# A change to a kernel

A Trainium2 kernel in raw Bass. Each change is traced through the code before it is run; then its result is given, and at the end why.

## The inputs

From the reference program:

~~~python
kernel_name = 'mk_flamingo_gated_d1_seqx_r8_75d11d'
~~~

The reference program's inputs, by name, type and shape:

~~~text
x: float32 [4, 512, 128]
ctx_1024: float32 [4, 77, 128]
mask_BxS2_bk0: bool [4, 77]
g_xattn: float32 [1]
g_ffn: float32 [1]
L0_xattn_W_Q: float32 [128, 128]
L0_xattn_b_Q: float32 [128]
L0_xattn_W_K: float32 [128, 128]
L0_xattn_b_K: float32 [128]
L0_xattn_W_V: float32 [128, 128]
L0_xattn_b_V: float32 [128]
L0_xattn_W_O: float32 [128, 128]
L0_xattn_b_O: float32 [128]
L0_ffn_Wr: float32 [128, 8]
L0_ffn_Wg: float32 [8, 128, 64]
L0_ffn_Wu: float32 [8, 128, 64]
L0_ffn_Wd: float32 [8, 64, 128]
L0_ffn_Sg: float32 [128, 128]
L0_ffn_Su: float32 [128, 128]
L0_ffn_Sd: float32 [128, 128]
L0_ffn_expert_bias: float32 [8]
~~~

## The kernel

This version passes the check below. Parts that the changes do not touch are left out, as marked.

~~~python
from contextlib import ExitStack
import concourse.bass as bass
from concourse import mybir
F32 = mybir.dt.float32
F32R = mybir.dt.float32r
U8 = mybir.dt.uint8
ALU = mybir.AluOpType
ACT = mybir.ActivationFunctionType
AX = mybir.AxisListType
P = 128
B = 4
S = 512
D = 128
NT = S // P
H = 16
DH = D // H
LK = 77
G = 4
HG = H // G
GR = HG * DH
TERMS = 3
KR = TERMS * GR
MR = 2 * HG
GK = HG * LK
HALF = 2 * GK
NC = 5
CH = 2 * NC
GS = 436
E = 8
FE = 64
EC = E * FE // P
FC = EC + 1
EPS = 1e-5
QB = 3
PR = 4
HR = 4
# ... lines 37 to 42 stand in the diff
def kx_parts(half, c):
    parts = []
    if P * c < GK:
        parts.append((2 * half, 2 * half * GS + P * c))
    if P * c + chunk_rows(c) > GK:
# ... lines 48 to 70 stand in the diff
            return stack.enter_context(nc.sbuf_tensor(name, shape, dt))
        def ps(name):
            return stack.enter_context(nc.psum_tensor(name, [P, 512], F32))
        def sem(name):
            return stack.enter_context(nc.semaphore(name))
# ... lines 76 to 85 stand in the diff
        WD = sb("WD", [P, FC, D])
        ID = sb("ID", [P, P])
        NEG_HALF = sb("NEG_HALF", [P, NT]); EULER = sb("EULER", [P, NT])
        RANK = sb("RANK", [P, E])
        WKX = sb("WKX", [D, G, TERMS, GR])
        WOG = sb("WOG", [D, D])
        BVB = sb("BVB", [D, P])
        BIAS = sb("BIAS", [P, D])
        SEL = sb("SEL", [LK, 3, LK], F32R)
# ... lines 95 to 107 stand in the diff
        CT = sb("CT", [D, B, 2, LK])
        ST1 = sb("ST1", [P, B, NT, 6]); MV1 = sb("MV1", [P, B, NT, 2])
        VE1 = sb("VE1", [P, B, NT]); RS1 = sb("RS1", [P, B, NT])
        XN = sb("XN", [P, 2, NT, D]); XNT = sb("XNT", [D, 2, S])
        QH = sb("QH", [D, 2, S], F32R); QL = sb("QL", [D, 2, S], F32R)
        QX = sb("QX", [KR + MR, QB, G, S], F32R)
        KF = sb("KF", [KR, 2, G, LK]); KS = sb("KS", [KR, 2, G, LK], F32R)
        KX = sb("KX", [KR + MR, QB, G * GS], F32R)
        VF = sb("VF", [LK, 2, 2, D // 2])
        VRH = sb("VRH", [LK, 2, 4, D // 2], F32R); VRL = sb("VRL", [LK, 2, 2, D // 2], F32R)
        VBD = sb("VBD", [P, QB, NC, 2, P])
        MX = sb("MX", [P, B, NT, H])
        MHL = sb("MHL", [P, B, NT, G, 2, HG], F32R)
        MT = sb("MT", [2 * H, 2, S], F32R)
        PROB = sb("PROB", [P, PR, S])
        LD = sb("LD", [P, S]); RD = sb("RD", [P, S])
        AT = sb("AT", [D, S])
        ST2 = sb("ST2", [P, B, NT, 6]); MV2 = sb("MV2", [P, B, NT, 2])
# ... lines 126 to 131 stand in the diff
        DM = sb("DM", [P, B, NT]); EX = sb("EX", [P, B, NT]); SM = sb("SM", [P, B, NT])
        W1 = sb("W1", [P, B, NT]); W2 = sb("W2", [P, B, NT])
        RA = sb("RA", [P, B, NT, E]); RB = sb("RB", [P, B, NT, E]); RW = sb("RW", [P, B, NT, E])
        RHL = sb("RHL", [P, B, NT, 2, E], F32R)
        RWT = sb("RWT", [2 * E, B, S], F32R)
        AR = sb("AR", [P, 2, S])
        SL, HID, OUT = XNT, PROB, XN
        dring = [ps("dring0"), ps("dring1")]
        sring = [ps("sring0"), ps("sring1")]
        acc = [ps("acc0"), ps("acc1")]
# ... lines 142 to 149 stand in the diff
        pool_step = sem("pool_step")
        const_ready = sem("const_ready")
        xb_ready = sem("xb_ready"); rs1_ready = sem("rs1_ready"); rs2_ready = sem("rs2_ready")
        ex_ready = sem("ex_ready"); wffn_ready = sem("wffn_ready")
        dve = sem("dve")
        prep = sem("prep")
        var1_ready = sem("var1_ready"); xn_ready = sem("xn_ready"); ql_ready = sem("ql_ready")
        ct_ready = sem("ct_ready"); ks_ready = sem("ks_ready"); vr_ready = sem("vr_ready")
        vbd_ready = sem("vbd_ready"); mhl_ready = sem("mhl_ready");
        bias_ready = sem("bias_ready")
        drained = sem("drained")
        at_ready = sem("at_ready"); x1_ready = sem("x1_ready"); var2_ready = sem("var2_ready")
# ... lines 162 to 167 stand in the diff
        x2h_ready = sem("x2h_ready"); rwt_ready = sem("rwt_ready"); silu_ready = sem("silu_ready")
        filled = sem("filled")
        t1_done = sem("t1_done"); q_done = sem("q_done"); bo_done = sem("bo_done")
# ... lines 171 to 178 stand in the diff
        def col(ap):
            return ap.rearrange("(p o) -> p o", o=1)
        def on_all(ap, n):
            return ap.rearrange("(o k) -> o k", o=1).to_broadcast([n, ap.shape[0]])
# ... lines 183 to 197 stand in the diff
                        sp.dma_start(QX[GR * term:GR * term + GR, b % QB, g, :].bitcast(F32),
                                     src[rows, b % 2, :].bitcast(F32)).then_inc(d_q[b], 16)
            def send_max(b):
                if b >= QB:
                    sp.wait_ge(s_done, CH * (b - QB + 1))
                sp.wait_ge(drained, DRAIN[("mt", b)] + 1)
# ... lines 204 to 214 stand in the diff
            sp.dma_start(WGU[:, 1, EC * P:], s_u).then_inc(d_ffn, 16)
            sp.dma_start(WD[:, 0:EC, :], w_d.rearrange("(c e) f d -> (e f) c d", c=EC)).then_inc(d_ffn, 16)
            sp.dma_start(WD[:, EC, :], s_d).then_inc(d_ffn, 16)
            sp.dma_start(WR[:], w_r).then_inc(d_ffn, 16)
# ... lines 219 to 229 left out
        def _(pool):
            steps = [0]
            def step(ins):
                steps[0] += 1
                ins.then_inc(pool_step, 1)
                pool.wait_ge(pool_step, steps[0])
            step(pool.memset(ID[:], 0.0))
            pool.affine_select(out=ID[:], in_=ID[:], compare_op=ALU.not_equal, fill=1.0, base=0,
# ... lines 238 to 261 stand in the diff
                    step(last)
            last.then_inc(const_ready, 1)
            def residual_bias(b):
                pool.wait_ge(d_x[b], 16)
                pool.wait_ge(bias_ready, 1)
                pool.tensor_tensor(XR[:, b], X[:, b], BIAS[:].unsqueeze(1).to_broadcast([P, NT, D]), ALU.add).then_inc(xb_ready, 1)
            residual_bias(0)
            pool.wait_ge(var1_ready, 3)
            rstd(MV1, VE1, RS1, 2, rs1_ready)
            pool.wait_ge(d_ffn, 16 * 7)
            pool.tensor_copy(WGUH[:], WGU[:]).then_inc(wffn_ready, 1)
            pool.tensor_copy(WRX[:, 0], WR[:]).then_inc(wffn_ready, 1)
            pool.wait_ge(wffn_ready, 2)
            pool.tensor_tensor(WRX[:, 1], WR[:], WRX[:, 0].bitcast(F32), ALU.subtract).then_inc(wffn_ready, 1)
            pool.wait_ge(var1_ready, 4)
            rstd(MV1, VE1, RS1, 3, rs1_ready)
            pool.tensor_tensor(WGUL[:], WGU[:], WGUH[:].bitcast(F32), ALU.subtract).then_inc(wffn_ready, 1)
            pool.wait_ge(tanh_ready, 1)
            pool.tensor_scalar(WDG[:], WD[:], TG[:, 1:2], None, ALU.mult).then_inc(wffn_ready, 1)
            for b in range(B):
                if b + 1 < B:
                    residual_bias(b + 1)
                pool.wait_ge(var2_ready, b + 1)
                rstd(MV2, VE2, RS2, b, rs2_ready)
                pool.wait_ge(dm_ready, b + 1)
# ... lines 287 to 312 stand in the diff
                               MI[KR:KR + MR, :].unsqueeze(1).unsqueeze(3).to_broadcast([MR, G, HG, LK]),
                               ACT.Copy).then_inc(ind_ready, 1)
            def kx(b):
                act.wait_ge(ks_ready, b + 1)
                if b >= QB:
                    act.wait_ge(s_done, CH * (b - QB + 1))
                for h in range(HG):
                    act.activation(KX[0:KR, b % QB].rearrange("p (g c) -> p g c", g=G)[:, :, LK * h:LK * h + LK],
                                   KS[:, b % 2].bitcast(F32), ACT.Copy, scale=MK[:, h:h + 1]).then_inc(kx_ready, 1)
            def exp(b, i):
                n = CH * b + i
                rows = chunk_rows(i % NC)
# ... lines 325 to 328 left out
            def inverse(b, half):
# ... lines 330 to 332 left out
                act.activation(LD[num], acc[n % 2][den, :], ACT.Ln).then_inc(ln_ready, 1)
# ... lines 334 to 337 left out
            def x2h(b):
                act.wait_ge(t2_done, b + 1)
                act.activation(X2H[:, b], post[:], ACT.Copy).then_inc(x2h_ready, 1)
            def rwt(b):
# ... lines 342 to 356 stand in the diff
                        exp(b, i)
                    if i == 0 and b >= 1:
                        inverse(b - 1, 1)
                    if i == 0 and b + 2 < B:
# ... lines 361 to 380 left out
        def _(v):
            steps = [0]
            def step(ins):
                steps[0] += 1
                ins.then_inc(dve, 1)
                v.wait_ge(dve, steps[0])
            def mark(ins):
                steps[0] += 1
                ins.then_inc(dve, 1)
                return steps[0]
            def stats(src, st, mv, b, ready):
# ... lines 392 to 394 left out
                for t in range(NT):
                    last = v.bn_aggr(mv[:, b, t], st[:, b, t])
                    if t < NT - 1:
                        mark(last)
                last.then_inc(ready, 1)
            def ln1_stats(b):
                v.wait_ge(d_x[b], 16)
                stats(X, ST1, MV1, b, var1_ready)
            def ln1_apply(b):
                v.wait_ge(rs1_ready, b + 1)
                if b >= 2:
                    v.wait_ge(t1_done, b - 1)
                for t in range(NT):
# ... lines 408 to 418 stand in the diff
            def keys_k(b):
                bank = full(("k", b))
                v.tensor_tensor(KF[:, b % 2], bank[0:KR, 0:GK].rearrange("p (g k) -> p g k", g=G),
                                BK[:].unsqueeze(2).to_broadcast([KR, G, LK]), ALU.add).then_inc(drained, 1)
                v.wait_ge(drained, DRAIN[("k", b)] + 1)
                if b >= 2:
                    v.wait_ge(kx_ready, HG * (b - 1))
                step(v.tensor_copy(KS[:, b % 2], KF[:, b % 2]))
                lo = slice(GR, 2 * GR)
                v.tensor_tensor(KS[lo, b % 2], KF[lo, b % 2], KS[lo, b % 2].bitcast(F32), ALU.subtract).then_inc(ks_ready, 1)
            def keys_v(b):
                bank = full(("v", b))
                v.tensor_scalar(VF[:, b % 2], bank[0:LK, 0:D].rearrange("p (a c) -> p a c", a=2), VE[:, b:b + 1], None, ALU.mult).then_inc(drained, 1)
                v.wait_ge(drained, DRAIN[("v", b)] + 1)
                if b >= 2:
                    v.wait_ge(filled, DRAIN[("vr", b - 2, 2)] + 1)
                mark(v.tensor_copy(VRH[:, b % 2, 0:4:3], VF[:, b % 2]))
                step(v.tensor_copy(VRH[:, b % 2, 1:3], VE[:, b:b + 1].unsqueeze(2).to_broadcast([LK, 2, D // 2])))
                v.tensor_tensor(VRL[:, b % 2], VF[:, b % 2], VRH[:, b % 2, 0:4:3].bitcast(F32), ALU.subtract).then_inc(vr_ready, 1)
            def keys_vr(b, i):
                bank = full(("vr", b, i))
                first, last = 2 * i, min(2 * i + 2, NC)
# ... lines 441 to 446 left out
            def maximum(b, n):
                bank = full(("mx", b, n))
                h0, h1 = MAXJ[n % 3]
                v.tensor_reduce(MX[:, b, n // 3, h0:h1], bank[:, 0:(h1 - h0) * LK].rearrange("p (h k) -> p h k", k=LK), AX.X, ALU.max).then_inc(drained, 1)
            def split_max(b):
                v.wait_ge(drained, DRAIN[("mx", b, 3 * NT - 1)] + 1)
                mx = MX[:, b].rearrange("p t (g r) -> p (t g) r", g=G)
                hl = MHL[:, b].rearrange("p t g m r -> p (t g) m r")
                step(v.tensor_scalar(hl[:, :, 0, :], mx, -1.0, None, ALU.mult))
                v.scalar_tensor_tensor(hl[:, :, 1, :], mx, -1.0, hl[:, :, 0, :].bitcast(F32), ALU.mult, ALU.subtract).then_inc(mhl_ready, 1)
            def max_rows(b):
                bank = full(("mt", b))
                if b >= 2:
                    v.wait_ge(d_m[b - 2], 16 * G)
                v.tensor_copy(MT[:, b % 2], bank[0:2 * H, :]).then_inc(drained, 1)
            def normalise(b, half):
                n = 2 * b + half
                num = slice(0, 64) if half == 0 else slice(64, P)
                v.wait_ge(rd_ready, n + 1)
                if b >= 1:
                    v.wait_ge(o_done, b)
                v.tensor_tensor(AT[num], acc[n % 2][num, :], RD[num], ALU.mult).then_inc(at_ready, 1)
            def residual(b):
                v.wait_ge(o_done, b + 1)
                v.wait_ge(xb_ready, b + 1)
                v.tensor_tensor(XR[:, b].rearrange("p t d -> p (t d)"), post[:], XR[:, b].rearrange("p t d -> p (t d)"), ALU.add).then_inc(x1_ready, 1)
# ... lines 473 to 505 left out
            def route_weights(b):
# ... lines 507 to 512 left out
                step(v.tensor_tensor(RW[:, b], RA[:, b], RB[:, b], ALU.add))
                step(v.tensor_copy(RHL[:, b, :, 0], RW[:, b]))
                v.tensor_tensor(RHL[:, b, :, 1], RW[:, b], RHL[:, b, :, 0].bitcast(F32), ALU.subtract).then_inc(rhl_ready, 1)
            def finish_rows(b):
                v.wait_ge(y_done, b + 1)
                if b >= 2:
# ... lines 519 to 561 stand in the diff
            v.wait_ge(tanh_ready, 1)
# ... lines 563 to 579 stand in the diff
                        for n in max_steps(i):
                            maximum(b + 1, n)
                    if i == 1 and b >= 1:
                        normalise(b - 1, 1)
                    if i == 2 and b + 2 < B:
                        ql(b + 2)
# ... lines 586 to 642 left out
        def _(pe):
            def drained_bank(use):
                n = DRAIN[use]
                if n >= 2:
                    pe.wait_ge(drained, n - 1)
# ... lines 648 to 668 stand in the diff
                last.then_inc(filled, 1)
            def keys_v(b):
                bank = drained_bank(("v", b))
                pe.matmul(bank[0:LK, 0:D], CT[:, b, 1], WV[:], start=True, stop=True).then_inc(filled, 1)
            def keys_vr(b, i):
                bank = drained_bank(("vr", b, i))
                pe.wait_ge(vr_ready, b + 1)
                sel = SEL[:].rearrange("p a k -> p (a k)")
                for c in range(2 * i, min(2 * i + 2, NC)):
                    at = P * c % LK
                    both = bank[:, 2 * P * (c - 2 * i):2 * P * (c - 2 * i + 1)]
                    pe.matmul(both, sel[:, at:at + P], VRH[:, b % 2].rearrange("p a n -> p (a n)"), start=True, stop=False)
                    last = pe.matmul(both.rearrange("p (q n) -> p q n", q=4)[:, 0:4:3], sel[:, at:at + P], VRL[:, b % 2],
                                     start=False, stop=True)
                last.then_inc(filled, 1)
            def maximum(b, n):
                bank = drained_bank(("mx", b, n))
                t = n // 3
                h0, h1 = MAXJ[n % 3]
                h = h0
                while h < h1:
                    g, end = h // HG, min(h1, (h // HG + 1) * HG)
                    at = GS * g + LK * (h - HG * g)
                    last = pe.matmul(bank[:, LK * (h - h0):LK * (end - h0)], QX[0:KR, b % QB, g, P * t:P * t + P],
                                     KX[0:KR, b % QB, at:at + LK * (end - h)], start=True, stop=True)
                    h = end
                last.then_inc(filled, 1)
            def max_rows(b):
                bank = drained_bank(("mt", b))
                pe.wait_ge(mhl_ready, b + 1)
                for t in range(NT):
                    last = pe.transpose(bank[0:2 * H, P * t:P * t + P], MHL[:, b, t].rearrange("p g m r -> p (g m r)").bitcast(F32), ID[:])
                last.then_inc(filled, 1)
            def scores(b, i):
                n = CH * b + i
                half, c = i // NC, i % NC
                rows = chunk_rows(c)
# ... lines 706 to 714 stand in the diff
                half, c = i // NC, i % NC
                rows = chunk_rows(c)
                if c == 0 and 2 * b + half >= 2:
                    pe.wait_ge(at_ready, 2 * b + half - 1)
                pe.wait_ge(exp_ready, n + 1)
                last = pe.matmul(acc[(2 * b + half) % 2][:], VBD[0:rows, b % QB, c, half], PROB[0:rows, n % PR],
                                 start=(c == 0), stop=(c == NC - 1))
                last.then_inc(pv_done, 1)
            def project(b):
# ... lines 724 to 726 left out
                for t in range(NT):
                    last = pe.matmul(post[:, D * t:D * t + D], AT[:, P * t:P * t + P], WOG[:], start=True, stop=True)
                last.then_inc(o_done, 1)
            def t2(b):
                pe.wait_ge(xn2_ready, NT * (b + 1))
                for t in range(NT):
                    last = pe.transpose(post[:, P * t:P * t + P], XN2[:, t], ID[:])
                last.then_inc(t2_done, 1)
            def logits(b):
# ... lines 736 to 738 left out
                for t in range(NT):
                    toks = slice(P * t, P * t + P)
                    at = 2 * E * t
# ... lines 742 to 773 left out
            def down(n):
                b, k = n // FC, n % FC
                c = CHUNK_ORDER[k]
                bank = (pre, post)[b % 2]
# ... lines 778 to 783 left out
                    pe.wait_ge(out_ready, b - 1)
                for t in range(NT):
                    last = pe.matmul(bank[:, D * t:D * t + D], HID[:, n % HR, P * t:P * t + P], WDG[:, c],
# ... lines 787 to 822 stand in the diff
                    if b + 1 < B:
                        if i == 0:
                            pe.wait_ge(kx_ready, HG * (b + 2))
                            pe.wait_ge(d_q[b + 1], 16 * TERMS * G)
                        for n in max_steps(i):
                            maximum(b + 1, n)
# ... lines 829 to 866 left out
def kernel(**inputs):
# ... lines 868 to 870 left out
    names = ["x", "ctx_1024", "mask_BxS2_bk0", "g_xattn", "g_ffn",
             "L0_xattn_W_Q", "L0_xattn_b_Q", "L0_xattn_W_K", "L0_xattn_b_K", "L0_xattn_W_V", "L0_xattn_b_V",
             "L0_xattn_W_O", "L0_xattn_b_O", "L0_ffn_Wr", "L0_ffn_Wg", "L0_ffn_Wu", "L0_ffn_Wd",
             "L0_ffn_Sg", "L0_ffn_Su", "L0_ffn_Sd", "L0_ffn_expert_bias"]
    nc = bacc.Bacc("TRN2", target_bir_lowering=False, num_devices=1)
    arrays, args = {}, []
    for name in names:
# ... lines 878 to 885 stand in the diff
~~~

## The check

Each version is built for the chip and then run in the instruction-level simulator with its race detector on. The run must end, and the outputs must be finite and agree with the reference within bounds. A version can fail by a data race, a semaphore race, a deadlock, NaN or inf, wrong values, a read of memory that it has not written, or a refusal by the build. The simulator fills memory that was never written with NaN and refuses most reads of bytes that still belong to an earlier tile.

## Change 1, to the kernel above

~~~diff
--- before.py
+++ after.py
@@ -37,6 +37,7 @@
 LAG = 2
 LAST_ROUTE = 10
 MAX_STEPS = [2, 2, 2, 2, 1, 1, 2]
+EARLY_MAX = 4
 MAXJ = [(0, 6), (6, 12), (12, 16)]
 def chunk_rows(c):
     return min(P, HALF - P * c)
@@ -48,23 +49,24 @@
         parts.append((2 * half + 1, 2 * half * GS + P + P * c))
     return parts
 def drain_order():
-    def keys(b):
-        return [("k", b), ("v", b)] + [("vr", b, i) for i in range(3)]
-    def maxima(b):
-        return [("mx", b, i) for i in range(3 * NT)] + [("mt", b)]
-    order = [("ct", b) for b in range(B)] + keys(0) + keys(1) + maxima(0)
+    def repeats(b):
+        return [("vr", b, i) for i in range(3)]
+    def maxima(b, steps=range(3 * NT)):
+        return [("mx", b, n) for n in steps]
+    order = ([("k", 0), ("v", 0)] + maxima(0, range(EARLY_MAX)) + repeats(0) + maxima(0, range(EARLY_MAX, 3 * NT))
+             + [("k", 1), ("mt", 0), ("v", 1)] + repeats(1))
     for b in range(B):
         if b + 1 < B:
-            order += maxima(b + 1)
+            order += maxima(b + 1) + [("mt", b + 1)]
         if b + 2 < B:
-            order += keys(b + 2)
+            order += [("k", b + 2), ("v", b + 2)] + repeats(b + 2)
     ups = [("up", n) for n in range(FC * B)]
     return order + ups[:LAST_ROUTE] + [("rt",)] + ups[LAST_ROUTE:]
 def max_steps(i):
     return range(sum(MAX_STEPS[:i]), sum(MAX_STEPS[:i + 1]))
 DRAIN = {use: n for n, use in enumerate(drain_order())}
 CHUNK_ORDER = [FC - 1] + list(range(EC))
-def build(nc, x, ctx, mask, g_att, g_ffn, w_q, b_q, w_k, b_k, w_v, b_v, w_o, b_o,
+def build(nc, x, ctx, mask, mask_t, g_att, g_ffn, w_q, b_q, b_qx, w_k, b_k, w_v, b_v, w_o, b_o,
           w_r, w_g, w_u, w_d, s_g, s_u, s_d, e_bias, out):
     with ExitStack() as stack:
         def sb(name, shape, dt=F32):
@@ -76,10 +78,10 @@
         X = sb("X", [P, B, NT, D])
         XR = sb("XR", [P, B, NT, D])
         CTX = sb("CTX", [LK, B, D])
-        MASK8 = sb("MASK8", [LK, B, LK], U8)
+        MASK8 = sb("MASK8", [LK, B, LK], U8); MASKT = sb("MASKT", [LK, B], U8)
         WQ = sb("WQ", [D, D]); WK = sb("WK", [D, D]); WV = sb("WV", [D, D]); WO = sb("WO", [D, D])
         BQ = sb("BQ", [D, 1]); BV = sb("BV", [D, 1]); BO = sb("BO", [P, D])
-        BK = sb("BK", [KR, G])
+        BK = sb("BK", [KR, G]); BQX = sb("BQX", [KR, G])
         GATES = sb("GATES", [P, 2]); TG = sb("TG", [P, 2])
         WR = sb("WR", [D, E]); EB = sb("EB", [P, E])
         WGU = sb("WGU", [D, 2, FC * P])
@@ -95,13 +97,13 @@
         BD = sb("BD", [P, NC, H // 2, DH])
         MK = sb("MK", [KR, HG])
         MI = sb("MI", [P, HG])
+        MIH = sb("MIH", [2 * H, H])
         SELE0 = sb("SELE0", [2 * E, E])
         SELE = sb("SELE", [2 * E, E, FE], F32R)
         WGUH = sb("WGUH", [D, 2, FC * P], F32R); WGUL = sb("WGUL", [D, 2, FC * P], F32R)
         WRX = sb("WRX", [D, 2, E], F32R)
         WDG = sb("WDG", [P, FC, D])
-        INV = sb("INV", [LK, B, LK]); VAL = sb("VAL", [LK, B, LK])
-        MW = sb("MW", [LK, B, LK]); MW2 = sb("MW2", [LK, B, LK])
+        INV = sb("INV", [LK, B, LK]); RV = sb("RV", [LK, B])
         NV = sb("NV", [LK, B]); NV1 = sb("NV1", [LK, B]); RNV = sb("RNV", [LK, B])
         VC = sb("VC", [LK, B]); ALLM = sb("ALLM", [LK, B]); VE = sb("VE", [LK, B])
         AI = sb("AI", [LK, B, 2, LK])
@@ -126,6 +128,8 @@
         VE2 = sb("VE2", [P, B, NT]); RS2 = sb("RS2", [P, B, NT])
         XN2 = sb("XN2", [P, NT, D])
         X2H = sb("X2H", [D, B, S], F32R); X2L = sb("X2L", [D, B, S], F32R)
+        WQX = PROB[:, 0, 0:TERMS * D].rearrange("p (g j r) -> p g j r", g=G, j=TERMS)
+        IND = X2L[0:2 * H].rearrange("p b s -> p (b s)")[:, S:S + H * LK]
         LG = sb("LG", [P, B, NT, E]); LG2 = sb("LG2", [P, B, NT, E])
         EQ = sb("EQ", [P, B, 2, NT, E]); CA = sb("CA", [P, B, 2, NT, E]); OH = sb("OH", [P, B, 2, NT, E])
         M12 = sb("M12", [P, B, 2, NT]); RK = sb("RK", [P, B, 2, NT])
@@ -142,8 +146,9 @@
         pre = ps("pre")
         post = ps("post")
         d_x = [sem(f"d_x{b}") for b in range(B)]
-        d_ctx = sem("d_ctx"); d_att = sem("d_att"); d_ffn = sem("d_ffn")
-        d_wq = sem("d_wq"); d_wk = sem("d_wk"); d_wv = sem("d_wv"); d_gate = sem("d_gate"); d_ql = [sem(f"d_ql{b}") for b in range(B)]
+        d_mask = sem("d_mask"); d_ctx = sem("d_ctx"); d_att = sem("d_att"); d_ffn = sem("d_ffn")
+        d_wq = sem("d_wq"); d_wk = sem("d_wk"); d_wv = sem("d_wv"); d_gate = sem("d_gate"); d_bq = sem("d_bq")
+        d_bk = sem("d_bk")
         d_q = [sem(f"d_q{b}") for b in range(B)]
         d_m = [sem(f"d_m{b}") for b in range(B)]
         d_out = [sem(f"d_out{b}") for b in range(B)]
@@ -162,6 +167,8 @@
         xn2_ready = sem("xn2_ready"); x2l_ready = sem("x2l_ready"); lg_ready = sem("lg_ready")
         dm_ready = sem("dm_ready"); rhl_ready = sem("rhl_ready")
         ar_ready = sem("ar_ready"); out_ready = sem("out_ready")
+        wqx_ready = sem("wqx_ready"); q0h_ready = sem("q0h_ready"); q0l_ready = sem("q0l_ready")
+        ct_done = sem("ct_done"); q0_done = sem("q0_done")
         tanh_ready = sem("tanh_ready"); ind_ready = sem("ind_ready")
         xnt_ready = sem("xnt_ready"); qh_ready = sem("qh_ready"); kx_ready = sem("kx_ready")
         exp_ready = sem("exp_ready"); ln_ready = sem("ln_ready"); rd_ready = sem("rd_ready")
@@ -171,8 +178,9 @@
         s_done = sem("s_done"); pv_done = sem("pv_done");
         o_done = sem("o_done"); t2_done = sem("t2_done"); lg_done = sem("lg_done"); rt_done = sem("rt_done")
         gate_done = sem("gate_done"); rw_done = sem("rw_done"); y_chunk = sem("y_chunk"); y_done = sem("y_done")
-        PREP_WK, PREP_SEL, PREP_MK, PREP_MI, PREP_WO, PREP_BVB, PREP_SELE = range(1, 8)
-        CONST_ID, CONST_PAD, CONST_POW, CONST_BD, CONST_RANK = 1, 2, 3, 4, 5
+        PREP_MK, PREP_MI, PREP_MIH, PREP_SELE0, PREP_SEL, PREP_SELE, PREP_AI, PREP_WO, PREP_BVB = range(1, 10)
+        CONST_ID, CONST_PAD, CONST_BD, CONST_RANK = 1, 2, 4, 5
+        Q0_BANK = [sring[0], sring[1], acc[0], acc[1]]
         block = stack.enter_context(nc.Block())
         def tok(ap, b):
             return ap.rearrange("b (p t) d -> b p t d", t=NT)[b]
@@ -183,15 +191,19 @@
         @block.sync
         def _(sp):
             sp.dma_start(X[:, 0], tok(x, 0)).then_inc(d_x[0], 16)
-            sp.dma_start(MASK8[:], mask.rearrange("(o b) k -> o b k", o=1).to_broadcast([LK, B, LK])).then_inc(d_ctx, 16)
+            sp.dma_start(MASK8[:], mask.rearrange("(o b) k -> o b k", o=1).to_broadcast([LK, B, LK])).then_inc(d_mask, 16)
+            sp.dma_start(MASKT[:], mask_t).then_inc(d_mask, 16)
             sp.dma_start(CTX[:], ctx.rearrange("b k d -> k b d")).then_inc(d_ctx, 16)
             sp.dma_start(X[:, 1], tok(x, 1)).then_inc(d_x[1], 16)
             sp.dma_start(WV[:], w_v).then_inc(d_wv, 16)
+            sp.dma_start(BQ[:], col(b_q)).then_inc(d_wq, 16)
+            sp.dma_start(X[:, 2], tok(x, 2)).then_inc(d_x[2], 16)
+            sp.dma_start(X[:, 3], tok(x, 3)).then_inc(d_x[3], 16)
             def send_q(b):
                 if b >= QB:
                     sp.wait_ge(s_done, CH * (b - QB + 1))
-                sp.wait_ge(qh_ready, b + 1)
-                sp.wait_ge(ql_ready, b + 1)
+                sp.wait_ge(qh_ready, b)
+                sp.wait_ge(ql_ready, b)
                 for g in range(G):
                     rows = slice(GR * g, GR * g + GR)
                     for term, src in enumerate((QH, QH, QL)):
@@ -204,11 +216,7 @@
                 for g in range(G):
                     sp.dma_start(QX[KR:KR + MR, b % QB, g, :].bitcast(F32),
                                  MT[MR * g:MR * g + MR, b % 2, :].bitcast(F32)).then_inc(d_m[b], 16)
-            send_q(0)
-            sp.dma_start(X[:, 2], tok(x, 2)).then_inc(d_x[2], 16)
             send_q(1)
-            sp.dma_start(X[:, 3], tok(x, 3)).then_inc(d_x[3], 16)
-            send_max(0)
             sp.dma_start(WGU[:, 0, 0:EC * P].rearrange("d (e f) -> d e f", e=E), w_g.rearrange("e d f -> d e f")).then_inc(d_ffn, 16)
             sp.dma_start(WGU[:, 1, 0:EC * P].rearrange("d (e f) -> d e f", e=E), w_u.rearrange("e d f -> d e f")).then_inc(d_ffn, 16)
             sp.dma_start(WGU[:, 0, EC * P:], s_g).then_inc(d_ffn, 16)
@@ -238,24 +246,28 @@
                                pattern=[[-1, P]], channel_multiplier=1).then_inc(const_ready, 1)
             step(pool.memset(NEG_HALF[:], -0.5))
             step(pool.memset(EULER[:], 2.718281828459045))
-            pad = KX[:].rearrange("p s (g c) -> p (s g) c", g=G)[:, :, GK:GS]
-            pool.memset(pad.bitcast(F32), 0.0).then_inc(const_ready, 1)
+            for term in range(TERMS):
+                pool.dma_start(BK[GR * term:GR * term + GR, :], b_k).then_inc(d_bk, 16)
             def rstd(mv, ve, rs, b, ready):
                 step(pool.tensor_scalar(ve[:, b], mv[:, b, :, 1], EPS, None, ALU.add))
                 pool.tensor_tensor(rs[:, b], ve[:, b], NEG_HALF[:], ALU.pow).then_inc(ready, 1)
             pool.wait_ge(var1_ready, 1)
             rstd(MV1, VE1, RS1, 0, rs1_ready)
-            pool.dma_start(WO[:], w_o).then_inc(d_att, 16)
-            pool.dma_start(BV[:], col(b_v)).then_inc(d_att, 16)
-            pool.dma_start(BO[:], on_all(b_o, P)).then_inc(d_att, 16)
-            pool.dma_start(EB[:], on_all(e_bias, P)).then_inc(d_att, 16)
+            pad = KX[:].rearrange("p s (g c) -> p (s g) c", g=G)[:, :, GK:GS]
+            pool.memset(pad.bitcast(F32), 0.0).then_inc(const_ready, 1)
+            pool.wait_ge(var1_ready, 2)
+            rstd(MV1, VE1, RS1, 1, rs1_ready)
             step(pool.memset(BD[:], 1.0))
             step(pool.affine_select(out=BD[:], in_=BD[:], compare_op=ALU.is_ge, fill=0.0, base=0,
                                     pattern=[[P, NC], [-LK, H // 2], [0, DH]], channel_multiplier=1))
             pool.affine_select(out=BD[:], in_=BD[:], compare_op=ALU.is_ge, fill=0.0, base=LK - 1,
                                pattern=[[-P, NC], [LK, H // 2], [0, DH]], channel_multiplier=-1).then_inc(const_ready, 2)
-            pool.wait_ge(var1_ready, 2)
-            rstd(MV1, VE1, RS1, 1, rs1_ready)
+            pool.dma_start(GATES[:, 0:1], on_all(g_att, P)).then_inc(d_gate, 16)
+            pool.dma_start(GATES[:, 1:2], on_all(g_ffn, P)).then_inc(d_gate, 16)
+            pool.dma_start(WO[:], w_o).then_inc(d_att, 16)
+            pool.dma_start(BV[:], col(b_v)).then_inc(d_att, 16)
+            pool.dma_start(BO[:], on_all(b_o, P)).then_inc(d_att, 16)
+            pool.dma_start(EB[:], on_all(e_bias, P)).then_inc(d_att, 16)
             for e in range(E):
                 last = pool.memset(RANK[:, e:e + 1], float(E - e))
                 if e < E - 1:
@@ -287,26 +299,35 @@
                 pool.tensor_tensor(EX[:, b], EULER[:], DM[:, b], ALU.pow).then_inc(ex_ready, 1)
         @block.scalar
         def _(act):
-            act.dma_start(GATES[:, 0:1], on_all(g_att, P)).then_inc(d_gate, 16)
-            act.dma_start(GATES[:, 1:2], on_all(g_ffn, P)).then_inc(d_gate, 16)
             act.dma_start(WQ[:], w_q).then_inc(d_wq, 16)
-            act.dma_start(BQ[:], col(b_q)).then_inc(d_wq, 16)
             act.dma_start(WK[:], w_k).then_inc(d_wk, 16)
             for term in range(TERMS):
-                act.dma_start(BK[GR * term:GR * term + GR, :], b_k).then_inc(d_wk, 16)
-            act.wait_ge(d_gate, 32)
-            act.activation(TG[:], GATES[:], ACT.Tanh).then_inc(tanh_ready, 1)
+                act.dma_start(BQX[GR * term:GR * term + GR, :], b_qx).then_inc(d_bq, 16)
             nc.scalar.preload_act_table_set("natural_log_exp_and_others")
+            def repeated(wx, w):
+                return act.activation(wx, w[:].rearrange("p (g r) -> p g r", g=G).unsqueeze(2).to_broadcast([D, G, TERMS, GR]), ACT.Copy)
+            act.wait_ge(d_wq, 16)
+            repeated(WQX, WQ).then_inc(wqx_ready, 1)
+            act.wait_ge(d_wk, 16)
+            repeated(WKX[:], WK).then_inc(wqx_ready, 1)
             def xnt(b):
                 act.wait_ge(t1_done, b + 1)
-                if b >= 2:
-                    act.wait_ge(q_done, b - 1)
+                if b == 2:
+                    act.wait_ge(q0_done, G)
+                if b == 3:
+                    act.wait_ge(q_done, 1)
                 act.activation(XNT[:, b % 2], pre[:], ACT.Copy).then_inc(xnt_ready, 1)
             def qh(b):
-                act.wait_ge(q_done, b + 1)
-                if b >= 2:
+                act.wait_ge(q_done, b)
+                if b >= 3:
                     act.wait_ge(d_q[b - 2], 16 * TERMS * G)
                 act.activation(QH[:, b % 2], pre[:], ACT.Identity, bias=BQ[:]).then_inc(qh_ready, 1)
+            def first_context(pair):
+                act.wait_ge(ct_done, pair + 1)
+                act.activation(CT[:, 2 * pair:2 * pair + 2].rearrange("p b a k -> p (b a k)"), post[:, 0:4 * LK], ACT.Copy).then_inc(ct_ready, 1)
+            def first_queries(g):
+                act.wait_ge(q0_done, g + 1)
+                act.activation(QX[0:KR, 0, g], Q0_BANK[g][0:KR, :], ACT.Identity, bias=BQX[:, g:g + 1]).then_inc(q0h_ready, 1)
             def indicator(s):
                 act.activation(KX[KR:KR + MR, s].rearrange("p (g c) -> p g c", g=G)[:, :, 0:GK]
                                .rearrange("p g (h k) -> p g h k", h=HG),
@@ -342,15 +363,25 @@
                 act.wait_ge(rt_done, b + 1)
                 act.activation(RWT[:, b], post[0:2 * E, :], ACT.Copy).then_inc(rwt_ready, 1)
             xnt(0)
-            qh(0)
-            act.wait_ge(prep, PREP_MI)
-            indicator(0)
+            first_context(0)
+            act.wait_ge(d_bq, 48)
+            first_queries(0)
+            first_queries(1)
+            kx(0)
+            first_queries(2)
+            first_queries(3)
+            first_context(1)
             xnt(1)
             qh(1)
-            kx(0)
+            act.wait_ge(prep, PREP_MIH)
+            act.activation(IND.rearrange("p (h k) -> p h k", h=H), MIH[:].unsqueeze(2).to_broadcast([2 * H, H, LK]), ACT.Copy).then_inc(ind_ready, 1)
             indicator(1)
+            act.wait_ge(d_gate, 32)
+            act.activation(TG[:], GATES[:], ACT.Tanh).then_inc(tanh_ready, 1)
+            nc.scalar.preload_act_table_set("natural_log_exp_and_others")
             kx(1)
             indicator(2)
+            indicator(0)
             for b in range(B):
                 for i in range(CH + LAG):
                     if i < CH:
@@ -408,11 +439,16 @@
                     v.tensor_scalar(XN[:, b % 2, t], X[:, b, t], MV1[:, b, t, 0:1], RS1[:, b, t:t + 1],
                                     ALU.subtract, ALU.mult).then_inc(xn_ready, 1)
             def ql(b):
-                v.wait_ge(q_done, b + 1)
-                v.wait_ge(qh_ready, b + 1)
-                if b >= 2:
+                v.wait_ge(q_done, b)
+                v.wait_ge(qh_ready, b)
+                if b >= 3:
                     v.wait_ge(d_q[b - 2], 16 * TERMS * G)
                 v.scalar_tensor_tensor(QL[:, b % 2], pre[:], BQ[:], QH[:, b % 2].bitcast(F32), ALU.add, ALU.subtract).then_inc(ql_ready, 1)
+            def first_queries(g):
+                lo = slice(2 * GR, KR)
+                v.wait_ge(q0h_ready, g + 1)
+                v.scalar_tensor_tensor(QX[lo, 0, g], Q0_BANK[g][lo, :], BQX[lo, g:g + 1], QX[lo, 0, g].bitcast(F32),
+                                       ALU.add, ALU.subtract).then_inc(q0l_ready, 1)
             def full(use):
                 v.wait_ge(filled, DRAIN[use] + 1)
                 return dring[DRAIN[use] % 2]
@@ -519,43 +555,56 @@
                     v.wait_ge(d_out[b - 2], 16)
                 bank = (pre, post)[b % 2]
                 v.tensor_tensor(OUT[:, b % 2].rearrange("p t d -> p (t d)"), bank[:], XR[:, b].rearrange("p t d -> p (t d)"), ALU.add).then_inc(out_ready, 1)
-            ln1_stats(0)
             v.wait_ge(const_ready, CONST_ID)
-            v.wait_ge(d_ctx, 32)
-            step(v.tensor_copy(INV[:], MASK8[:]))
-            mark(v.tensor_reduce(NV[:], INV[:], AX.X, ALU.add))
-            ident = ID[0:LK, 0:LK].unsqueeze(1).to_broadcast([LK, B, LK])
-            step(v.tensor_tensor(VAL[:], INV[:], ident, ALU.mult))
-            ln1_apply(0)
-            mark(v.tensor_reduce(VC[:], VAL[:], AX.X, ALU.add))
-            step(v.tensor_scalar(NV1[:], NV[:], -1.0, float(LK), ALU.mult, ALU.add))
-            step(v.tensor_scalar(ALLM[:], NV1[:], 0.0, None, ALU.is_equal))
-            step(v.tensor_scalar(NV1[:], NV1[:], 1.0, None, ALU.max))
-            step(v.reciprocal(RNV[:], NV1[:]))
-            step(v.tensor_scalar(VC[:], VC[:], -1.0, 1.0, ALU.mult, ALU.add))
-            mark(v.tensor_tensor(VE[:], VC[:], ALLM[:], ALU.add))
-            step(v.tensor_tensor(MW[:], INV[:], RNV[:].unsqueeze(2).to_broadcast([LK, B, LK]), ALU.mult))
-            step(v.tensor_tensor(MW2[:], MW[:], ident, ALU.add))
-            mark(v.tensor_copy(AI[:, :, 1], ident))
-            step(v.tensor_tensor(AI[:, :, 0], MW2[:], VC[:].unsqueeze(2).to_broadcast([LK, B, LK]), ALU.mult))
-            v.wait_ge(d_wk, 64)
-            v.tensor_copy(WKX[:], WK[:].rearrange("p (g r) -> p g r", g=G).unsqueeze(2).to_broadcast([D, G, TERMS, GR])).then_inc(prep, 1)
-            v.tensor_copy(SEL[:], ID[0:LK, 0:LK].unsqueeze(1).to_broadcast([LK, 3, LK])).then_inc(prep, 1)
             v.tensor_reduce(MK[:], ID[0:KR, 0:KR].rearrange("p (j h d) -> p h j d", j=TERMS, h=HG), AX.XY, ALU.add).then_inc(prep, 1)
             v.tensor_reduce(MI[KR:KR + MR], ID[KR:KR + MR, KR:KR + MR].rearrange("p (j h) -> p h j", h=HG), AX.X, ALU.add).then_inc(prep, 1)
-            ql(0)
+            v.tensor_reduce(MIH[:].rearrange("p (g h) -> p g h", g=G), ID[0:2 * H, 0:2 * H].rearrange("p (g j h) -> p g h j", g=G, j=2), AX.X, ALU.add).then_inc(prep, 1)
+            v.tensor_reduce(SELE0[:], ID[0:2 * E, 0:2 * E].rearrange("p (j e) -> p e j", j=2), AX.X, ALU.add).then_inc(prep, 1)
+            v.tensor_copy(SEL[:], ID[0:LK, 0:LK].unsqueeze(1).to_broadcast([LK, 3, LK])).then_inc(prep, 1)
+            v.wait_ge(prep, PREP_SELE0)
+            v.tensor_copy(SELE[:], SELE0[:].unsqueeze(2).to_broadcast([2 * E, E, FE])).then_inc(prep, 1)
+            ln1_stats(0)
+            v.wait_ge(d_mask, 32)
+            mark(v.tensor_scalar(VC[:], MASKT[:], -1.0, 1.0, ALU.mult, ALU.add))
+            step(v.tensor_copy(INV[:], MASK8[:]))
+            step(v.tensor_reduce(NV[:], INV[:], AX.X, ALU.add))
+            step(v.tensor_scalar(NV1[:], NV[:], -1.0, float(LK), ALU.mult, ALU.add))
+            ln1_apply(0)
+            mark(v.tensor_scalar(ALLM[:], NV1[:], 0.0, None, ALU.is_equal))
+            step(v.tensor_scalar(NV1[:], NV1[:], 1.0, None, ALU.max))
+            ident = ID[0:LK, 0:LK].unsqueeze(1).to_broadcast([LK, B, LK])
+            mark(v.tensor_copy(AI[:, :, 1], ident))
+            step(v.reciprocal(RNV[:], NV1[:]))
+            step(v.tensor_tensor(RV[:], RNV[:], VC[:], ALU.mult))
+            for b in range(B):
+                mark_a = mark(v.scalar_tensor_tensor(AI[:, b, 0], ID[0:LK, 0:LK], VC[:, b:b + 1], ID[0:LK, 0:LK], ALU.mult, ALU.mult))
+            v.wait_ge(dve, mark_a)
+            for b in range(B):
+                v.scalar_tensor_tensor(AI[:, b, 0], INV[:, b], RV[:, b:b + 1], AI[:, b, 0], ALU.mult, ALU.add).then_inc(prep if b == B - 1 else dve, 1)
+                if b < B - 1:
+                    steps[0] += 1
+            mark(v.tensor_tensor(VE[:], VC[:], ALLM[:], ALU.add))
             ln1_stats(1)
-            for b in range(B):
-                bank = full(("ct", b))
-                v.tensor_copy(CT[:, b].rearrange("p a k -> p (a k)"), bank[:, 0:2 * LK]).then_inc(drained, 1)
+            first_queries(0)
+            v.wait_ge(d_bk, 48)
+            keys_k(0)
+            first_queries(1)
+            keys_v(0)
             ln1_apply(1)
-            keys_k(0)
-            keys_v(0)
+            first_queries(2)
+            first_queries(3)
+            for n in range(EARLY_MAX):
+                maximum(0, n)
             v.wait_ge(const_ready, CONST_BD)
             for i in range(3):
                 keys_vr(0, i)
-            ql(1)
+            for n in range(EARLY_MAX, 3 * NT):
+                maximum(0, n)
+                if n == EARLY_MAX:
+                    ql(1)
+            split_max(0)
             keys_k(1)
+            max_rows(0)
             keys_v(1)
             for i in range(3):
                 keys_vr(1, i)
@@ -563,17 +612,10 @@
             v.wait_ge(d_att, 64)
             v.tensor_scalar(WOG[:], WO[:], TG[:, 0:1], None, ALU.mult).then_inc(prep, 1)
             v.tensor_copy(BVB[:], BV[:].to_broadcast([D, P])).then_inc(prep, 1)
-            v.tensor_reduce(SELE0[:], ID[0:2 * E, 0:2 * E].rearrange("p (j e) -> p e j", j=2), AX.X, ALU.add).then_inc(prep, 1)
-            v.wait_ge(prep, PREP_SELE)
-            mark_sele = mark(v.tensor_copy(SELE[:], SELE0[:].unsqueeze(2).to_broadcast([2 * E, E, FE])))
-            for n in range(3 * NT):
-                maximum(0, n)
-            split_max(0)
+            ln1_stats(2)
+            ln1_apply(2)
             v.wait_ge(bo_done, 1)
             v.scalar_tensor_tensor(BIAS[:], BO[:], TG[:, 0:1], post[:, 0:D], ALU.mult, ALU.add).then_inc(bias_ready, 1)
-            max_rows(0)
-            ln1_stats(2)
-            ln1_apply(2)
             for b in range(B):
                 for i in range(CH + LAG):
                     if b + 1 < B:
@@ -648,21 +690,29 @@
                 return dring[n % 2]
             def t1(b):
                 pe.wait_ge(xn_ready, NT * (b + 1))
-                if b >= 1:
-                    pe.wait_ge(qh_ready, b)
-                    pe.wait_ge(ql_ready, b)
+                if b == 1:
+                    pe.wait_ge(xnt_ready, 1)
+                if b >= 2:
+                    pe.wait_ge(qh_ready, b - 1)
+                    pe.wait_ge(ql_ready, b - 1)
                 for t in range(NT):
                     last = pe.transpose(pre[:, P * t:P * t + P], XN[:, b % 2, t], ID[:])
                 last.then_inc(t1_done, 1)
             def q(b):
                 pe.wait_ge(xnt_ready, b + 1)
                 pe.matmul(pre[:], WQ[:], XNT[:, b % 2], start=True, stop=True).then_inc(q_done, 1)
-            def context(b):
-                bank = drained_bank(("ct", b))
-                pe.matmul(bank[:, 0:2 * LK], CTX[:, b], AI[:, b].rearrange("p a k -> p (a k)"), start=True, stop=True).then_inc(filled, 1)
+            def context(pair):
+                if pair > 0:
+                    pe.wait_ge(ct_ready, pair)
+                for b in (2 * pair, 2 * pair + 1):
+                    at = 2 * LK * (b - 2 * pair)
+                    last = pe.matmul(post[:, at:at + 2 * LK], CTX[:, b], AI[:, b].rearrange("p a k -> p (a k)"), start=True, stop=True)
+                last.then_inc(ct_done, 1)
+            def first_queries(g):
+                pe.matmul(Q0_BANK[g][0:KR, :], WQX[:, g].rearrange("p j r -> p (j r)"), XNT[:, 0], start=True, stop=True).then_inc(q0_done, 1)
             def keys_k(b):
                 bank = drained_bank(("k", b))
-                pe.wait_ge(drained, DRAIN[("ct", b)] + 1)
+                pe.wait_ge(ct_ready, b // 2 + 1)
                 for g in range(G):
                     last = pe.matmul(bank[0:KR, LK * g:LK * g + LK], WKX[:, g].rearrange("p a r -> p (a r)"), CT[:, b, 0],
                                      start=True, stop=True)
@@ -706,9 +756,13 @@
                 if n >= 2:
                     pe.wait_ge(exp_ready, n - 1)
                 parts = kx_parts(half, c)
+                depth = KR if b == 0 else KR + MR
                 for k, (g, at) in enumerate(parts):
-                    last = pe.matmul(sring[n % 2][0:rows, :], KX[:, b % QB, at:at + rows], QX[:, b % QB, g],
-                                     start=(k == 0), stop=(k == len(parts) - 1))
+                    last = pe.matmul(sring[n % 2][0:rows, :], KX[0:depth, b % QB, at:at + rows], QX[0:depth, b % QB, g],
+                                     start=(k == 0), stop=(b > 0 and k == len(parts) - 1))
+                if b == 0:
+                    at = half * HALF + P * c
+                    last = pe.matmul(sring[n % 2][0:rows, :], IND[:, at:at + rows], MT[:, 0], start=False, stop=True)
                 last.then_inc(s_done, 1)
             def weigh(b, i):
                 n = CH * b + i
@@ -787,36 +841,46 @@
                                      start=(k == 0 and t == 0), stop=(k == FC - 1 and t == NT - 1), skip_group_check=True)
                 last.then_inc(y_done if k == FC - 1 else y_chunk, 1)
             pe.wait_ge(const_ready, CONST_ID)
-            pe.wait_ge(d_wq, 32)
             t1(0)
-            q(0)
-            pe.wait_ge(d_ctx, 32)
-            pe.wait_ge(prep, PREP_MI)
-            for b in range(B):
-                context(b)
-            t1(1)
-            q(1)
+            pe.wait_ge(d_ctx, 16)
+            pe.wait_ge(prep, PREP_AI)
+            context(0)
+            pe.wait_ge(wqx_ready, 1)
+            pe.wait_ge(xnt_ready, 1)
+            first_queries(0)
+            pe.wait_ge(wqx_ready, 2)
             keys_k(0)
+            first_queries(1)
             pe.wait_ge(d_wv, 16)
             keys_v(0)
+            first_queries(2)
+            first_queries(3)
+            context(1)
+            t1(1)
+            pe.wait_ge(d_wq, 32)
+            q(1)
+            pe.wait_ge(kx_ready, HG)
+            pe.wait_ge(q0l_ready, G)
+            for n in range(EARLY_MAX):
+                maximum(0, n)
             for i in range(3):
                 keys_vr(0, i)
+            for n in range(EARLY_MAX, 3 * NT):
+                maximum(0, n)
             keys_k(1)
+            max_rows(0)
             keys_v(1)
             for i in range(3):
                 keys_vr(1, i)
             pe.wait_ge(prep, PREP_BVB)
+            pe.wait_ge(ct_ready, 2)
             pe.matmul(post[:, 0:D], BVB[:], WOG[:], start=True, stop=True).then_inc(bo_done, 1)
-            for n in range(3 * NT):
-                if n == 0:
-                    pe.wait_ge(kx_ready, HG)
-                    pe.wait_ge(d_q[0], 16 * TERMS * G)
-                maximum(0, n)
-            max_rows(0)
-            pe.wait_ge(ind_ready, QB)
+            pe.wait_ge(drained, DRAIN[("mt", 0)] + 1)
+            pe.wait_ge(ind_ready, QB + 1)
             pe.wait_ge(const_ready, CONST_PAD)
             for b in range(B):
-                pe.wait_ge(d_m[b], 16 * G)
+                if b > 0:
+                    pe.wait_ge(d_m[b], 16 * G)
                 for i in range(CH + LAG):
                     if i < CH:
                         scores(b, i)
@@ -878,8 +942,14 @@
         a = np.ascontiguousarray(inputs[name])
         if name == "L0_xattn_b_K":
             a = np.ascontiguousarray(a.reshape(G, GR).T)
-        arrays[f"in_{name}"] = a
-        args.append(nc.dram_tensor(f"in_{name}", a.shape, mybir.dt.from_np(a.dtype), kind="ExternalInput").ap())
+        views = [a]
+        if name == "mask_BxS2_bk0":
+            views.append(np.ascontiguousarray(a.T))
+        if name == "L0_xattn_b_Q":
+            views.append(np.ascontiguousarray(a.reshape(G, GR).T))
+        for i, a in enumerate(views):
+            arrays[f"in{i}_{name}"] = a
+            args.append(nc.dram_tensor(f"in{i}_{name}", a.shape, mybir.dt.from_np(a.dtype), kind="ExternalInput").ap())
     result = nc.dram_tensor("out_0", (B, S, D), F32, kind="ExternalOutput").ap()
     build(nc, *args, result)
     return run_bass_kernel_spmd(nc, [arrays], core_ids=[0]).results[0]["out_0"]
~~~

### Trace

1. Hunks in order.
   - Constants: `EARLY_MAX = 4`; `drain_order` drops `ct` and interleaves uses 0 and 1.
   - Signature: `mask_t` and `b_qx`.
   - Buffers: MASKT, BQX, MIH, RV; VAL, MW, MW2 removed. WQX is a view of PROB plane 0, columns 0:384. IND is a view of X2L rows 0:32, columns 512:1744.
   - Semaphores: d_mask, d_bq, d_bk, wqx_ready, q0h_ready, q0l_ready, ct_done, q0_done; new PREP_ numbers, CONST_POW dropped; Q0_BANK = sring0, sring1, acc0, acc1.
   - SP: mask loads go to d_mask, BQ moves here on d_wq; `send_q(0)` and `send_max(0)` are dropped.
   - Pool: BK on d_bk; pad memset, gates and d_att loads move.
   - ACT: WQX and WKX copies, first context, first queries, IND, later Tanh.
   - DVE: mask arithmetic rewritten, `first_queries`, reordered preparation.
   - PE: `context(pair)` into post, `first_queries`, reordered maxima, `scores` with IND for b = 0.
   - Host: extra transposed views.

2. Drain order against code. The list begins k0, v0, mx0..3, vr0..2, mx4..11, k1, mt0, v1, vr(1). PE issues keys_k(0), keys_v(0), maximum 0..3, three keys_vr(0), maximum 4..11, keys_k(1), max_rows(0), keys_v(1), three keys_vr(1). DVE drains them in that same sequence. Ring slots n % 2 and `filled` counts therefore agree.

3. Does preparation numbering hold? DVE increments prep for MK 1, MI 2, MIH 3, SELE0 4, SEL 5, SELE 6, the last AI at b = 3 makes 7, WOG 8, BVB 9. `range(1, 10)` names exactly those. All nine come from DVE alone. The first three AI updates increment dve instead, and `steps[0] += 1` three times keeps the counter true.

4. AI values. VC = 1 − MASKT, which equals the former diagonal pick. AI[:, b, 0] becomes ID·ID·VC, then INV·RV + AI with RV = RNV·VC. That is the former (INV·RNV + ident)·VC. `v.wait_ge(dve, mark_a)` separates the two passes over the same bytes, and `step` covers RV.

5. First queries. `pe.matmul(Q0_BANK[g][0:KR, :], WQX[:, g]...)` has 96 output rows, each 32-row block the same query group. ACT writes rounded rows 0:96 of QX slot 0 with bias BQX. DVE waits `q0h_ready >= g + 1` and overwrites rows 64:96 with bank + bias − rounded value, so the terms are QH, QH, QL as `send_q` gives them. The DVE instruction has one PSUM input and starts at partition 64, which is legal. Bank reuse by scores and weigh follows `pe.wait_ge(q0l_ready, G)`, reached only after all four banks were read by both engines.

6. Aliases. Could exp(0, 0) overwrite WQX in PROB plane 0 while a first query still reads it? exp follows s_done of scores(0, 0), a later matmul than all four first queries, and the Trainium skill states that matmuls complete in program order; closed. IND sits in X2L planes 1 to 3. The x2l writer is among the left out lines; its batch 1 data passes through t2(1), which PE issues only after batch 0 scores in the attention pipeline.

7. Scores for b = 0. Depth is 96; the added matmul is IND[:, at:at + rows] against MT[:, 0], 32 rows. The last part has `stop=(b > 0 and ...)` false and the IND matmul carries stop=True. MT slot 0 is guarded by `pe.wait_ge(drained, DRAIN[("mt", 0)] + 1)`. IND, and indicators 1, 2, 0, give ind_ready 4 = QB + 1. KX pad is covered by CONST_PAD = 2, with ID the first increment and pad the second, both from Pool.

8. Deadlock walk. ACT kx(0) stands between first_queries 1 and 2 and needs ks_ready 1. DVE supplies it after first_queries(0), which needs q0h 1, already given. PE keys_k(0) needs wqx_ready 2 and ct_ready 1, both earlier on ACT. PE q(1) needs xnt_ready 2, which ACT gives after first_context(1); PE issued context(1) and t1(1) before q(1). DVE ql(1) at n = 4 needs qh_ready 1, issued by ACT after xnt(1). tanh_ready follows prep 3 and d_gate 32. No cycle appears.

9. DMA semaphores, one by one. d_mask is waited at 32 with two loads; d_ctx at 16 with one; d_bq at 48 with three; d_bk at 48 with three; d_wk at 16 with one; d_wv at 16 with one; d_gate at 32 with two; d_att at 64 with four. Each waits for its whole total.

10. d_wq is different. ACT issues `act.dma_start(WQ[:], w_q).then_inc(d_wq, 16)`. SP issues `sp.dma_start(BQ[:], col(b_q)).then_inc(d_wq, 16)`. The total is 32. The new ACT code has `act.wait_ge(d_wq, 16)` before `repeated(WQX, WQ)`. Is anything making WQ's increments the first sixteen?

11. BQ is issued on SP after X0, the two masks, CTX, X1 and WV, and SP has no wait before it. WQ is issued first on ACT, a different queue. No line makes the BQ transfer wait for WQ. The Trainium skill's DMA page says a semaphore counts up to 16 engines finishing independently, that two DMAs in flight sharing one semaphore let a partial wait pass before the first has landed, and that issue order does not order them. BQ's 16 can meet the wait while WQ is still in flight, or the two can mix. On HWDGE the sequencer even posts 16 − k at once, which makes mixtures easier where k is below 16; these two loads span 128 partitions, so k is 16.

12. The earlier version asked for `pe.wait_ge(d_wq, 32)` before any WQ use, so the total covered both loads. That wait survives only ahead of q(1), too late for the ACT read of WQ. The next wait on the ACT queue, d_wk 16, concerns WK. Thus the value 16 on d_wq is ambiguous and the read of WQ is ordered with its load only by luck of timing. Likely timing has WQ land first, so the numbers may well be right, but the ambiguity stands on the semaphore itself.

13. Remaining places. Context in post: BVB's matmul into post waits ct_ready 2, so both ACT reads are done. t1(1) overwrites pre after xnt_ready 1. XNT slot 0 reuse waits `q0_done >= G`. Host views append mask then mask_t, and b_q then b_qx, matching the signature.

14. Weighing. The one fault found is the wait on d_wq at 16, which increments from two unordered DMAs can meet; the unordered read of WQ is its consequence. The forecast is a semaphore race reported at that wait, ahead of any value error, which needs an unlucky order.

Verdict before the run: it fails with a semaphore race (chance of passing: 12 in 100).

### Result

The version failed with a semaphore race.

~~~text
SemaphoreRace: SP (I-58) increments semaphore 108:d_wq from 16 to 32 and is not ordered after Activation (I-249)'s wait for it >= 16, which can be met by Activation (I-242) (incremented it to 16) and also by this update: on hardware the wait may pass after either.
~~~

## Trying a fix

Steps 10 to 12 found this fault. Activation (I-242) is the WQ load, SP (I-58) the BQ load, and Activation (I-249) `act.wait_ge(d_wq, 16)`. Only the full 32 identifies WQ. Separately, dropping `send_max(0)` leaves `d_m[0]` at 0 for `max_rows(2)`, mended as well.

~~~diff
--- before.py
+++ after.py
@@ -307,5 +307,5 @@
             def repeated(wx, w):
                 return act.activation(wx, w[:].rearrange("p (g r) -> p g r", g=G).unsqueeze(2).to_broadcast([D, G, TERMS, GR]), ACT.Copy)
-            act.wait_ge(d_wq, 16)
+            act.wait_ge(d_wq, 32)
             repeated(WQX, WQ).then_inc(wqx_ready, 1)
             act.wait_ge(d_wk, 16)
@@ -493,5 +493,7 @@
             def max_rows(b):
                 bank = full(("mt", b))
-                if b >= 2:
+                if b == 2:
+                    v.wait_ge(s_done, CH)
+                if b >= 3:
                     v.wait_ge(d_m[b - 2], 16 * G)
                 v.tensor_copy(MT[:, b % 2], bank[0:2 * H, :]).then_inc(drained, 1)
~~~

At 32 both loads are counted and nothing further increments `d_wq`; SP issues BQ without a prior wait, so ACT cannot stall there. `max_rows(2)` now waits for the ten batch 0 score groups, the actual readers of MT slot 0, instead of a DMA that no longer exists. PE issues those before batch 2 maxima, so no cycle is expected. Left-out lines and other hidden alias races remain the risk. Chance of passing: 80 in 100.

The patched version deadlocked.

~~~text
DeadlockException: Deadlock detected!
simulate(): machine quiescent with 15 timeline(s) still parked — deadlock:
  Core 0: PL waits for DVE, DVE waits for PL.
  Core 0: PL is stuck at I-190 (TensorTensor, kernel.py:279): bias_ready (Sem143) is 0 and must be >= 1. DVE I-705 (TensorScalarPtr, kernel.py:620) would add 1, but comes 5 instructions after I-699, where DVE is stuck.
  Core 0: DVE is stuck at I-699 (EventSemaphore, ju
~~~

### A second try, on top of the first

The first report is gone, so its cause was right; this deadlock, set off by the change's reordering, was hidden behind it. Pool stands at I-190, the add in `residual_bias(0)`, needing `bias_ready` 1. DVE would give that at I-705, the BIAS instruction, but is stuck at I-699, whose line is cut. The code explains it: `ln1_apply(2)` now precedes BIAS and waits `rs1_ready` 3. Batches 0 and 1 supply two increments; Pool's third comes from `rstd(MV1, VE1, RS1, 2, rs1_ready)`, after `residual_bias(0)`. Each engine waits for a later instruction of the other. BIAS must therefore precede `ln1_apply(2)`, as before the change. `ln1_stats(2)` needs only `d_x[2]` and may stay ahead. Moving Pool's rstd instead would disturb more of its order.

~~~diff
--- before.py
+++ after.py
@@ -616,7 +616,7 @@
             v.tensor_copy(BVB[:], BV[:].to_broadcast([D, P])).then_inc(prep, 1)
             ln1_stats(2)
-            ln1_apply(2)
             v.wait_ge(bo_done, 1)
             v.scalar_tensor_tensor(BIAS[:], BO[:], TG[:, 0:1], post[:, 0:D], ALU.mult, ALU.add).then_inc(bias_ready, 1)
+            ln1_apply(2)
             for b in range(B):
                 for i in range(CH + LAG):
~~~

DVE reaches BIAS with WOG and BVB already given, and PE's `bo_done` needs nothing later from DVE. Pool then passes `residual_bias(0)`, finds `var1_ready` 3 from the stats, and supplies the third `rs1_ready`, so the cycle opens. No count changes. The main risk is a further fault in the long pipeline, since the run stopped during preparation: the IND view of X2L and the left-out SP order have not been exercised. Chance of passing: 79 in 100.

The patched version passed the check.

The pass confirms the three edits together; the `max_rows` hunk was not tested alone, and the patched version was not run on a chip. The last patch cures the deadlock but gives up `ln1_apply(2)` ahead of BIAS; ACT's first copy now also waits for BQ. Mending Pool instead would merely exchange `residual_bias(0)` with the `rstd` after its wait, not "disturb more of its order", so "BIAS must therefore precede" is too strict. The second try is also wrong that the run stopped in preparation with IND not exercised: DVE at I-699 had passed its wait for `tanh_ready`, which ACT gives after writing IND, and no printed wait kept PE from the first `scores(0, i)`, which read it. The `d_m[0]` claim rests on left-out SP lines.

## Why change 1 failed

The Trainium skill's DMA page gives the deciding rule: a partial wait on a semaphore shared by two DMAs in flight can pass before the first has landed. Before the change both loads already shared `d_wq`, but its only printed wait was `pe.wait_ge(d_wq, 32)`, the whole total.

The second fault's rule: two engines deadlock when each waits for a count that the other gives only later in its own order.

On a chip WQX could be copied from bytes of WQ not yet landed, so a chip would be harmed too (not run).

The trace in hindsight. The forecast was right; steps 10 to 12 decided it, with the true cause.

Step 8 is false: "No cycle appears". The first try's run showed the cycle between Pool's `residual_bias(0)` and DVE's `ln1_apply(2)`, and the patched version opens it by restoring BIAS to its place before `ln1_apply(2)`.

Step 1 notes that `send_max(0)` is dropped, but the trace missed that `max_rows(2)` still waits for `d_m[0]` at 64: likely another hang, as SP's later lines are left out. The patched version waits on `s_done` there, so no run showed it.

Step 6's x2l claim rested on left-out lines.

To carry over. When a change adds a partial wait on a semaphore that two DMAs increment, from one queue or from two, check whether the other DMA's count can meet it. When loads, sends or compute steps move or go, recheck every wait that depended on their place.
